# A change to a kernel

A Trainium2 kernel in Tile. Each change is traced through the code before it is run; then its result is given, and at the end why.

## The kernel

This version passes the check below.

~~~python
from contextlib import ExitStack
import concourse.bass as bass
import concourse.tile as tile
from concourse import mybir
from concourse.masks import make_causal_mask, make_identity
from concourse._compat import with_exitstack
F32 = mybir.dt.float32
AF = mybir.ActivationFunctionType
ALU = mybir.AluOpType
AX = mybir.AxisListType
PSUM = bass.MemoryType.PSUM
P = 128
L = 512
E = 256
KC = E // P
H = 16
D = E // H
W = 17
HALO = W // 2
T = L // P
NX = 8
FF = 1024
GB = 2
GT = GB * T
NEG = -3.0e38
EPS = 1e-5
@with_exitstack
def decoder_layer_kernel(
    ctx: ExitStack,
    tc: tile.TileContext,
    x: bass.AP,
    cx: bass.AP,
    wq: bass.AP,
    wkv: bass.AP,
    wwin: bass.AP,
    wout: bass.AP,
    gain: bass.AP,
    shift: bass.AP,
    bwin: bass.AP,
    rwt: bass.AP,
    w1: bass.AP,
    w2: bass.AP,
    out: bass.AP,
):
    nc = tc.nc
    B = x.shape[0]
    groups, b = [], 0
    while b < B:
        groups.append(range(b, min(b + (GB if b else 1), B)))
        b = groups[-1].stop
    cpool = ctx.enter_context(tc.tile_pool(name="const", bufs=1))
    gpool = ctx.enter_context(tc.tile_pool(name="group", bufs=2))
    apool = ctx.enter_context(tc.tile_pool(name="attn", bufs=1))
    spool = ctx.enter_context(tc.tile_pool(name="small", bufs=2))
    wpool = ctx.enter_context(tc.tile_pool(name="weights", bufs=3))
    hpool = ctx.enter_context(tc.tile_pool(name="hidden", bufs=9))
    ps_h = ctx.enter_context(tc.tile_pool(name="ps_h", bufs=2, space=PSUM))
    ps_o = ctx.enter_context(tc.tile_pool(name="ps_o", bufs=2, space=PSUM))
    ps_m = ctx.enter_context(tc.tile_pool(name="ps_m", bufs=4, space=PSUM))
    wall = cpool.tile([P, KC, 3 * E + 2 * H], F32, name="wall")
    nc.sync.dma_start(wall[:, :, 0:E], wq.rearrange("(k p) n -> p k n", p=P))
    nc.sync.dma_start(wall[:, :, E : 3 * E], wkv.rearrange("(k p) n -> p k n", p=P))
    nc.sync.dma_start(wall[:, :, 3 * E :], wwin.rearrange("(k p) n -> p k n", p=P))
    ident = cpool.tile([P, P], F32, name="ident")
    make_identity(nc, ident)
    causal = cpool.tile([P, P], F32, name="causal")
    make_causal_mask(nc, causal, mask_val=-1.0e10)
    eps = cpool.tile([P, 1], F32, name="eps")
    nc.gpsimd.memset(eps, EPS)
    pos = cpool.tile([P, W], F32, name="pos")
    nc.gpsimd.iota(
        pos, [[1, W]], base=-HALO, channel_multiplier=0, allow_small_or_imprecise_dtypes=True
    )
    rel = cpool.tile([P, W], F32, name="rel")
    nc.scalar.activation(rel, pos, AF.Abs)
    rank = cpool.tile([P, NX], F32, name="rank")
    nc.gpsimd.iota(
        rank, [[-1, NX]], base=NX, channel_multiplier=0, allow_small_or_imprecise_dtypes=True
    )
    khalo = cpool.tile([P, T + 2 * HALO, E], F32, name="khalo")
    vhalo = cpool.tile([P, T + 2 * HALO, E], F32, name="vhalo")
    nc.vector.memset(khalo, 0.0)
    nc.gpsimd.memset(vhalo, 0.0)
    gain_sb = cpool.tile([P, 2 * E], F32, name="gain_sb")
    shift_sb = cpool.tile([P, 2 * E], F32, name="shift_sb")
    bwin_sb = cpool.tile([P, 2 * H], F32, name="bwin_sb")
    wout_sb = cpool.tile([P, KC, E], F32, name="wout_sb")
    rwt_sb = cpool.tile([P, KC, NX], F32, name="rwt_sb")
    def load_rest():
        nc.sync.dma_start(bwin_sb, bwin.to_broadcast([P, 2 * H]))
        nc.sync.dma_start(gain_sb, gain.to_broadcast([P, 2 * E]))
        nc.sync.dma_start(shift_sb, shift.to_broadcast([P, 2 * E]))
        nc.sync.dma_start(wout_sb, wout.rearrange("(k p) n -> p k n", p=P))
        nc.sync.dma_start(rwt_sb, rwt.rearrange("(k p) n -> p k n", p=P))
    def transposed(dst, src, by_token):
        for kc in range(KC):
            pt = ps_m.tile([P, L], F32, tag="m", name="pt")
            for t in range(T):
                nc.tensor.transpose(
                    pt[:, t * P : (t + 1) * P], src[:, t, kc * P : (kc + 1) * P], ident
                )
            d = dst[:, kc, :]
            if by_token == "split":
                nc.scalar.copy(
                    d.rearrange("c (t p) -> c t p", t=T), pt.rearrange("c (p t) -> c t p", t=T)
                )
            elif by_token == "merge":
                nc.scalar.copy(
                    d.rearrange("c (p t) -> c p t", t=T), pt.rearrange("c (t p) -> c p t", t=T)
                )
            else:
                nc.scalar.copy(d, pt)
            yield
    def layernorm(a):
        st = spool.tile([P, T, nc.vector.BN_STATS_DIM], F32, tag="st", name="st")
        mv = spool.tile([P, T, nc.vector.BN_AGGR_DIM], F32, tag="mv", name="mv")
        for j in range(T):
            nc.vector.bn_stats(st[:, j, :], a[:, j, :])
            nc.vector.bn_aggr(mv[:, j, :], st[:, j, :])
        rs = spool.tile([P, T], F32, tag="rs", name="rs")
        nc.scalar.activation(rs, mv[:, :, 1], AF.Sqrt, bias=eps)
        nc.vector.reciprocal(rs, rs)
        for j in range(T):
            nc.vector.tensor_scalar(
                a[:, j, :], a[:, j, :], mv[:, j, 0:1], rs[:, j : j + 1], ALU.subtract, ALU.mult
            )
    def spread(halo):
        own = halo[:, HALO : HALO + T, :]
        for by in (-2, -1, 1, 2):
            at = HALO + by * T
            n = P - abs(by)
            cuts = [(0, n)] if n % 14 == 0 else [(0, n - 1), (n - 1, n)]
            for lo, hi in cuts:
                s, d = (lo, lo - by) if by < 0 else (lo + by, lo)
                nc.sync.dma_start(
                    halo[d : d + hi - lo, at : at + T, :], own[s : s + hi - lo, :, :]
                )
    def local_attention(xb):
        xT = apool.tile([P, KC, L], F32, tag="T", name="xT", bufs=3)
        yield from transposed(xT, xb, "split")
        qk = apool.tile([P, T, 2 * E], F32, tag="qk", name="qk")
        wp = spool.tile([P, T, 2 * H], F32, tag="wp", name="wp")
        var = spool.tile([P, T, 2 * H], F32, tag="var", name="var")
        for t in range(T):
            pa = ps_m.tile([P, 2 * E], F32, tag="m", name="pa")
            pb = ps_m.tile([P, E + 2 * H], F32, tag="m", name="pb")
            for kc in range(KC):
                lhs = xT[:, kc, t * P : (t + 1) * P]
                nc.tensor.matmul(
                    pa, lhs, wall[:, kc, 0 : 2 * E], start=(kc == 0), stop=(kc == KC - 1)
                )
            for kc in range(KC):
                lhs = xT[:, kc, t * P : (t + 1) * P]
                nc.tensor.matmul(
                    pb, lhs, wall[:, kc, 2 * E :], start=(kc == 0), stop=(kc == KC - 1)
                )
            nc.scalar.activation(qk[:, t, :], pa, AF.Silu)
            nc.scalar.activation(vhalo[:, HALO + t, :], pb[:, 0:E], AF.Silu)
            nc.vector.tensor_tensor(wp[:, t, :], pb[:, E:], bwin_sb, ALU.add)
            yield
        nc.scalar.activation(wp, wp, AF.Silu)
        spread(vhalo)
        yield
        for t in range(T):
            qt = qk[:, t, :].rearrange("p (h d) -> p h d", d=D)
            mean = spool.tile([P, 2 * H], F32, tag="mean", name="mean")
            nc.vector.tensor_reduce(mean, qt, AX.X, ALU.add)
            nc.vector.scalar_tensor_tensor(
                qt, mean[:, :, None].to_broadcast([P, 2 * H, D]), -1.0 / D, qt, ALU.mult, ALU.add
            )
            sq = apool.tile([P, 2 * E], F32, tag="sq", name="sq", bufs=2)
            nc.scalar.activation(sq, qk[:, t, :], AF.Square)
            nc.vector.tensor_reduce(
                var[:, t, :], sq.rearrange("p (h d) -> p h d", d=D), AX.X, ALU.add
            )
            yield
        nc.scalar.activation(var, var, AF.Sqrt, bias=eps, scale=1.0 / D)
        nc.vector.reciprocal(var, var)
        for t in range(T):
            qt = qk[:, t, :].rearrange("p (h d) -> p h d", d=D)
            nc.vector.tensor_tensor(
                qt, qt, var[:, t, :, None].to_broadcast([P, 2 * H, D]), ALU.mult
            )
            nc.gpsimd.tensor_tensor(qk[:, t, :], qk[:, t, :], gain_sb, ALU.mult)
            nc.gpsimd.tensor_tensor(
                khalo[:, HALO + t, :], qk[:, t, E:], shift_sb[:, E:], ALU.add
            )
            nc.gpsimd.tensor_tensor(
                qk[:, t, 0:E], qk[:, t, 0:E], shift_sb[:, 0:E], ALU.add
            )
            yield
        spread(khalo)
        nc.scalar.activation(wp, wp, AF.Sigmoid)
        width = spool.tile([P, T, H], F32, tag="width", name="width")
        sharp = spool.tile([P, T, H], F32, tag="sharp", name="sharp")
        nc.vector.tensor_scalar(width, wp[:, :, 0:H], float(HALO), 0.5, ALU.mult, ALU.add)
        nc.vector.tensor_scalar(sharp, wp[:, :, H:], 9.5, 0.5, ALU.mult, ALU.add)
        pen = apool.tile([P, T * H, W], F32, tag="s", name="pen", bufs=3)
        full = [P, T * H, W]
        nc.vector.tensor_tensor(
            pen,
            rel[:, None, :].to_broadcast(full),
            width.rearrange("p t h -> p (t h)")[:, :, None].to_broadcast(full),
            ALU.subtract,
        )
        nc.vector.tensor_tensor(
            pen, pen, sharp.rearrange("p t h -> p (t h)")[:, :, None].to_broadcast(full), ALU.mult
        )
        nc.scalar.activation(pen, pen, AF.Sigmoid)
        yield
        HH = H // 2
        C = HH * D
        s = apool.tile([P, T * H, W], F32, tag="s", name="s", bufs=3)
        for t in range(T):
            for c in range(2):
                prod = apool.tile([P, W, C], F32, tag="prod", name="prod", bufs=2)
                nc.vector.tensor_tensor(
                    prod,
                    khalo[:, t : t + W, c * C : (c + 1) * C],
                    qk[:, t, None, c * C : (c + 1) * C].to_broadcast([P, W, C]),
                    ALU.mult,
                )
                nc.vector.tensor_reduce(
                    s[:, t * H + c * HH : t * H + (c + 1) * HH, :],
                    prod.rearrange("p w (h d) -> p h w d", d=D),
                    AX.X,
                    ALU.add,
                )
                yield
        nc.vector.scalar_tensor_tensor(s, pen, -4.0e4, s, ALU.mult, ALU.add)
        top = spool.tile([P, T * H], F32, tag="top", name="top")
        nc.vector.tensor_reduce(top, s, AX.X, ALU.max)
        nc.vector.tensor_tensor(s, s, top[:, :, None].to_broadcast(full), ALU.subtract)
        nc.scalar.activation(s, s, AF.Exp, scale=0.25)
        den = spool.tile([P, T * H], F32, tag="den", name="den")
        nc.vector.tensor_reduce(den, s, AX.X, ALU.add)
        nc.vector.reciprocal(den, den)
        yield
        o = apool.tile([P, T, E], F32, tag="o", name="o")
        for t in range(T):
            for c in range(2):
                prod = apool.tile([P, W, C], F32, tag="prod", name="prod", bufs=2)
                a = s[:, t * H + c * HH : t * H + (c + 1) * HH, :]
                nc.vector.tensor_tensor(
                    prod.rearrange("p w (h d) -> p w h d", d=D),
                    vhalo[:, t : t + W, c * C : (c + 1) * C].rearrange(
                        "p w (h d) -> p w h d", d=D
                    ),
                    a.rearrange("p h w -> p w h")[:, :, :, None].to_broadcast([P, W, HH, D]),
                    ALU.mult,
                )
                nc.vector.tensor_reduce(
                    o[:, t, c * C : (c + 1) * C], prod.rearrange("p w c -> p c w"), AX.X, ALU.add
                )
                yield
        oh = o.rearrange("p t (h d) -> p (t h) d", d=D)
        nc.vector.tensor_tensor(
            oh, oh, den[:, :, None].to_broadcast([P, T * H, D]), ALU.mult
        )
        oT = apool.tile([P, KC, L], F32, tag="T", name="oT", bufs=3)
        yield from transposed(oT, o, "merge")
        for jj in range(T // 2):
            py = ps_m.tile([P, 2, E], F32, tag="m", name="py")
            for j in range(2):
                for kc in range(KC):
                    at = (2 * jj + j) * P
                    nc.tensor.matmul(
                        py[:, j, :],
                        oT[:, kc, at : at + P],
                        wout_sb[:, kc, :],
                        start=(kc == 0),
                        stop=(kc == KC - 1),
                    )
            y = spool.tile([P, 2, E], F32, tag="y", name="y", bufs=1)
            nc.scalar.activation(y, py, AF.Silu)
            xj = xb[:, 2 * jj : 2 * jj + 2, :]
            nc.vector.tensor_tensor(xj, xj, y, ALU.add)
            yield
        layernorm(xb)
        yield
    def cross_attention(xb, c):
        cT = apool.tile([P, KC, L], F32, tag="T", name="cT", bufs=3)
        yield from transposed(cT, c, "keep")
        xT = apool.tile([P, KC, L], F32, tag="T", name="x1T", bufs=3)
        yield from transposed(xT, xb, "keep")
        for j in range(T):
            n = (j + 1) * P
            ps = ps_m.tile([P, L], F32, tag="m", name="ps")
            for kc in range(KC):
                nc.tensor.matmul(
                    ps[:, :n],
                    xT[:, kc, j * P : n],
                    cT[:, kc, :n],
                    start=(kc == 0),
                    stop=(kc == KC - 1),
                )
            nc.vector.tensor_tensor(ps[:, j * P : n], ps[:, j * P : n], causal, ALU.add)
            top = spool.tile([P, 1], F32, tag="xtop", name="xtop")
            nc.vector.tensor_reduce(top, ps[:, :n], AX.X, ALU.max)
            nc.vector.tensor_scalar_mul(top, top, -1.0 / 16.0)
            pr = spool.tile([P, L], F32, tag="pr", name="pr")
            den = spool.tile([P, 1], F32, tag="xden", name="xden")
            nc.scalar.activation(
                pr[:, :n], ps[:, :n], AF.Exp, bias=top, scale=1.0 / 16.0, accum_out=den
            )
            nc.vector.reciprocal(den, den)
            pt = ps_m.tile([P, L], F32, tag="m", name="pt2")
            for i in range(j + 1):
                nc.tensor.transpose(
                    pt[:, i * P : (i + 1) * P], pr[:, i * P : (i + 1) * P], ident
                )
            prT = spool.tile([P, L], F32, tag="prT", name="prT")
            nc.scalar.copy(prT[:, :n], pt[:, :n])
            yield
            po = ps_m.tile([P, E], F32, tag="m", name="po")
            for i in range(j + 1):
                nc.tensor.matmul(
                    po, prT[:, i * P : (i + 1) * P], c[:, i, :], start=(i == 0), stop=(i == j)
                )
            nc.vector.scalar_tensor_tensor(
                xb[:, j, :], po, den, xb[:, j, :], ALU.mult, ALU.add
            )
            yield
        layernorm(xb)
        yield
    def route(xT, rw):
        pr = ps_m.tile([P, T, NX], F32, tag="m", name="pscore")
        for j in range(T):
            for kc in range(KC):
                nc.tensor.matmul(
                    pr[:, j, :],
                    xT[:, kc, j * P : (j + 1) * P],
                    rwt_sb[:, kc, :],
                    start=(kc == 0),
                    stop=(kc == KC - 1),
                )
        full = [P, T, NX]
        def small(name, shape):
            return spool.tile(shape, F32, tag=name, name=name)
        sc = small("sc", full)
        nc.vector.tensor_copy(sc, pr)
        hot, top = [], []
        for n in range(2):
            m = small(f"m{n}", [P, T])
            nc.vector.tensor_reduce(m, sc, AX.X, ALU.max)
            eq = small("eq", full)
            nc.vector.tensor_tensor(eq, sc, m[:, :, None].to_broadcast(full), ALU.is_equal)
            nc.vector.tensor_tensor(eq, eq, rank[:, None, :].to_broadcast(full), ALU.mult)
            first = small("first", [P, T])
            nc.vector.tensor_reduce(first, eq, AX.X, ALU.max)
            oh = small(f"oh{n}", full)
            nc.vector.tensor_tensor(oh, eq, first[:, :, None].to_broadcast(full), ALU.is_equal)
            if n == 0:
                nc.vector.scalar_tensor_tensor(sc, oh, NEG, sc, ALU.mult, ALU.add)
            hot.append(oh)
            top.append(m)
        ex = small("ex", [P, T])
        nc.vector.tensor_tensor(ex, top[1], top[0], ALU.subtract)
        nc.scalar.activation(ex, ex, AF.Exp)
        inv = small("inv", [P, T])
        nc.vector.tensor_scalar_add(inv, ex, 1.0)
        nc.vector.reciprocal(inv, inv)
        nc.vector.tensor_tensor(ex, ex, inv, ALU.mult)
        nc.vector.tensor_tensor(rw, hot[0], inv[:, :, None].to_broadcast(full), ALU.mult)
        nc.vector.tensor_tensor(
            hot[1], hot[1], ex[:, :, None].to_broadcast(full), ALU.mult
        )
        nc.vector.tensor_tensor(rw, rw, hot[1], ALU.add)
    def attend(group, acc, x2T, rw):
        for i, b in enumerate(group):
            xb = acc[:, i * T : (i + 1) * T, :]
            nc.sync.dma_start(xb, x[b].rearrange("(j p) c -> p j c", p=P))
            if b == 0:
                load_rest()
            c = apool.tile([P, T, E], F32, tag="ctx", name="c")
            nc.sync.dma_start(c, cx[b].rearrange("(j p) c -> p j c", p=P))
            yield from local_attention(xb)
            yield from cross_attention(xb, c)
            yield from transposed(x2T[:, :, i, :], xb, "keep")
            route(x2T[:, :, i, :], rw[:, i * T : (i + 1) * T, :])
            yield
    def experts(group, acc, x2T, rw):
        NF = FF // P
        for e in range(NX):
            w1s, w2s = [], []
            for hf in range(2):
                w1h = wpool.tile([P, KC, FF // 2], F32, tag="w1", name="w1h")
                nc.sync.dma_start(w1h, w1[e, hf])
                w1s.append(w1h)
            for hf in range(2):
                w2h = wpool.tile([P, NF // 2, E], F32, tag="w2", name="w2h")
                nc.sync.dma_start(w2h, w2[e, hf])
                w2s.append(w2h)
            for i, b in enumerate(group):
                hs = []
                for fc in range(NF):
                    hf, f = divmod(fc, NF // 2)
                    ph = ps_h.tile([P, L], F32, tag="h", name="ph")
                    for kc in range(KC):
                        nc.tensor.matmul(
                            ph,
                            w1s[hf][:, kc, f * P : (f + 1) * P],
                            x2T[:, kc, i, :],
                            start=(kc == 0),
                            stop=(kc == KC - 1),
                        )
                    h = hpool.tile([P, L], F32, tag="hid", name="h")
                    nc.scalar.activation(h, ph, AF.Gelu)
                    hs.append(h)
                    yield
                for j in range(T):
                    po = ps_o.tile([P, E], F32, tag="o", name="pf")
                    for fc in range(NF):
                        hf, f = divmod(fc, NF // 2)
                        nc.tensor.matmul(
                            po,
                            hs[fc][:, j * P : (j + 1) * P],
                            w2s[hf][:, f, :],
                            start=(fc == 0),
                            stop=(fc == NF - 1),
                        )
                    k = i * T + j
                    nc.vector.scalar_tensor_tensor(
                        acc[:, k, :], po, rw[:, k, e : e + 1], acc[:, k, :], ALU.mult, ALU.add
                    )
                    yield
                if e == NX - 1:
                    a = acc[:, i * T : (i + 1) * T, :]
                    layernorm(a)
                    nc.sync.dma_start(out[b].rearrange("(j p) c -> p j c", p=P), a)
    def group_tiles():
        acc = gpool.tile([P, GT, E], F32, tag="acc", name="acc")
        x2T = gpool.tile([P, KC, GB, L], F32, tag="x2T", name="x2T")
        rw = gpool.tile([P, GT, NX], F32, tag="rw", name="rw")
        return acc, x2T, rw
    cur = group_tiles()
    steps = sum(1 for _ in attend(groups[0], *cur))
    for n, group in enumerate(groups):
        after = groups[n + 1] if n + 1 < len(groups) else ()
        nxt = group_tiles() if after else None
        ahead = attend(after, *nxt) if after else iter(())
        per_step = steps * len(after) / (0.9 * NX * len(group) * (FF // P + T))
        owed = 0.0
        for _ in experts(group, *cur):
            owed += per_step
            while owed >= 1.0:
                next(ahead, None)
                owed -= 1.0
        for _ in ahead:
            pass
        cur = nxt
def kernel(**inputs):
    import numpy as np
    import concourse.bacc as _bacc
    import concourse.tile as _tile
    from concourse import mybir as _mybir
    from concourse.bass_utils import run_bass_kernel_spmd as _run
    a = {k: np.asarray(v) for k, v in inputs.items()}
    half = FF // 2
    given = {
        "x": a["x"],
        "ctx": a["ctx_1024"],
        "wq": a["L0_attn_Wq"],
        "wkv": a["L0_attn_Wkv"],
        "wwin": a["L0_attn_Wwin"],
        "wout": a["L0_attn_Wout"],
        "gain": np.concatenate([np.tile(a["L0_attn_q_g"], H), np.tile(a["L0_attn_k_g"], H)])[None],
        "shift": np.concatenate([np.tile(a["L0_attn_q_b"], H), np.tile(a["L0_attn_k_b"], H)])[None],
        "bwin": a["L0_attn_bwin"][None],
        "rwt": a["L0_ffn_router_w"].T,
        "w1": a["L0_ffn_expert_w1"].reshape(NX, 2, half, KC, P).transpose(0, 1, 4, 3, 2),
        "w2": a["L0_ffn_expert_w2"].reshape(NX, E, 2, half // P, P).transpose(0, 2, 4, 3, 1),
    }
    nc = _bacc.Bacc("TRN2", target_bir_lowering=False, num_devices=1)
    arrays, args = {}, []
    for name, v in given.items():
        v = np.ascontiguousarray(v)
        arrays[f"in_{name}_dram"] = v
        args.append(
            nc.dram_tensor(
                f"in_{name}_dram", v.shape, _mybir.dt.from_np(v.dtype), kind="ExternalInput"
            ).ap()
        )
    args.append(
        nc.dram_tensor("out_0_dram", a["x"].shape, F32, kind="ExternalOutput").ap()
    )
    with _tile.TileContext(nc) as tc:
        decoder_layer_kernel(tc, *args)
    r = _run(nc, [arrays], core_ids=[0])
    return r.results[0]["out_0_dram"]
~~~

## The check

Each version is built for the chip and then run in the instruction-level simulator with its race detector on. The run must end, and the outputs must be finite and agree with the reference within bounds. A version can fail by a data race, a semaphore race, a deadlock, NaN or inf, wrong values, a read of memory that it has not written, or a refusal by the build. The simulator fills memory that was never written with NaN and refuses most reads of bytes that still belong to an earlier tile. Tile gives a tile its slot at its first write; tiles of one tag take their slots in the order in which the code first writes them, while other ready work may be reordered; a deadlock over slots is found when the kernel is built.

## Change 1, to the kernel above

~~~diff
--- before.py
+++ after.py
@@ -20,8 +20,10 @@
 T = L // P
 NX = 8
 FF = 1024
-GB = 2
-GT = GB * T
+TS = 256
+SJ = TS // P
+ROW = E + 1 + NX
+I32 = mybir.dt.int32
 NEG = -3.0e38
 EPS = 1e-5
 @with_exitstack
@@ -44,16 +46,17 @@
 ):
     nc = tc.nc
     B = x.shape[0]
-    groups, b = [], 0
-    while b < B:
-        groups.append(range(b, min(b + (GB if b else 1), B)))
-        b = groups[-1].stop
+    N = B * L
+    tiles_max = (2 * N + NX * (TS - 1)) // TS
+    last = N // TS
     cpool = ctx.enter_context(tc.tile_pool(name="const", bufs=1))
-    gpool = ctx.enter_context(tc.tile_pool(name="group", bufs=2))
+    xpool = ctx.enter_context(tc.tile_pool(name="rows", bufs=2))
+    ypool = ctx.enter_context(tc.tile_pool(name="sorted", bufs=2))
+    dpool = ctx.enter_context(tc.tile_pool(name="dram", bufs=1, space=bass.MemoryType.DRAM))
     apool = ctx.enter_context(tc.tile_pool(name="attn", bufs=1))
     spool = ctx.enter_context(tc.tile_pool(name="small", bufs=2))
-    wpool = ctx.enter_context(tc.tile_pool(name="weights", bufs=3))
-    hpool = ctx.enter_context(tc.tile_pool(name="hidden", bufs=9))
+    wpool = ctx.enter_context(tc.tile_pool(name="weights", bufs=4))
+    hpool = ctx.enter_context(tc.tile_pool(name="hidden", bufs=5))
     ps_h = ctx.enter_context(tc.tile_pool(name="ps_h", bufs=2, space=PSUM))
     ps_o = ctx.enter_context(tc.tile_pool(name="ps_o", bufs=2, space=PSUM))
     ps_m = ctx.enter_context(tc.tile_pool(name="ps_m", bufs=4, space=PSUM))
@@ -76,6 +79,61 @@
     rank = cpool.tile([P, NX], F32, name="rank")
     nc.gpsimd.iota(
         rank, [[-1, NX]], base=NX, channel_multiplier=0, allow_small_or_imprecise_dtypes=True
+    )
+    before = cpool.tile([P, P], F32, name="before")
+    nc.gpsimd.memset(before, 1.0)
+    nc.gpsimd.affine_select(
+        before, before, [[1, P]], ALU.is_gt, 0.0, base=0, channel_multiplier=-1
+    )
+    ones = cpool.tile([P, P], F32, name="ones")
+    nc.gpsimd.memset(ones, 1.0)
+    expert = cpool.tile([P, NX], F32, name="expert")
+    nc.gpsimd.iota(
+        expert, [[1, NX]], base=0, channel_multiplier=0, allow_small_or_imprecise_dtypes=True
+    )
+    region = cpool.tile([P, NX], F32, name="region")
+    nc.gpsimd.iota(
+        region, [[N, NX]], base=0, channel_multiplier=0, allow_small_or_imprecise_dtypes=True
+    )
+    number = cpool.tile([P, tiles_max], F32, name="number")
+    nc.gpsimd.iota(
+        number, [[1, tiles_max]], base=0, channel_multiplier=0,
+        allow_small_or_imprecise_dtypes=True,
+    )
+    slot = cpool.tile([P, SJ], F32, name="slot")
+    nc.gpsimd.iota(
+        slot, [[P, SJ]], base=0, channel_multiplier=1, allow_small_or_imprecise_dtypes=True
+    )
+    nowhere = cpool.tile([P, SJ], F32, name="nowhere")
+    nc.gpsimd.iota(
+        nowhere, [[P, SJ]], base=N, channel_multiplier=1, allow_small_or_imprecise_dtypes=True
+    )
+    token = cpool.tile([P, B * T], F32, name="token")
+    nc.gpsimd.iota(
+        token, [[P, B * T]], base=0, channel_multiplier=1, allow_small_or_imprecise_dtypes=True
+    )
+    zero = cpool.tile([P, NX], F32, name="zero")
+    nc.gpsimd.memset(zero, 0.0)
+    count = cpool.tile([P, NX], F32, name="count")
+    nc.vector.tensor_copy(count, region)
+    done = cpool.tile([P, NX], F32, name="done")
+    nc.vector.memset(done, 0.0)
+    sorted_x = dpool.tile([NX * N + TS, ROW], F32, name="sorted_x")
+    total = dpool.tile([N + TS, E], F32, name="total")
+    FILL = 4
+    blank = cpool.tile([P, FILL * ROW], F32, name="blank")
+    nc.gpsimd.memset(blank, 0.0)
+    NB = N // P // FILL
+    for e in range(NX):
+        nc.scalar.dma_start(
+            sorted_x[e * N : (e + 1) * N, :].rearrange("(p n f) c -> p n (f c)", p=P, f=FILL),
+            blank[:, None, :].to_broadcast([P, NB, FILL * ROW]),
+        )
+    nc.scalar.dma_start(
+        sorted_x[NX * N :, :].rearrange("(p f) c -> p (f c)", p=P), blank[:, 0 : SJ * ROW]
+    )
+    nc.scalar.dma_start(
+        total[N:, :].rearrange("(p f) c -> p (f c)", p=P), blank[:, 0 : SJ * E]
     )
     khalo = cpool.tile([P, T + 2 * HALO, E], F32, name="khalo")
     vhalo = cpool.tile([P, T + 2 * HALO, E], F32, name="vhalo")
@@ -323,7 +381,10 @@
             yield
         layernorm(xb)
         yield
-    def route(xT, rw):
+    def route(xr, b):
+        xb = xr[:, :, 0:E]
+        xT = apool.tile([P, KC, L], F32, tag="T", name="x2T", bufs=3)
+        yield from transposed(xT, xb, "keep")
         pr = ps_m.tile([P, T, NX], F32, tag="m", name="pscore")
         for j in range(T):
             for kc in range(KC):
@@ -335,8 +396,8 @@
                     stop=(kc == KC - 1),
                 )
         full = [P, T, NX]
-        def small(name, shape):
-            return spool.tile(shape, F32, tag=name, name=name)
+        def small(name, shape, dtype=F32):
+            return spool.tile(shape, dtype, tag=name, name=name)
         sc = small("sc", full)
         nc.vector.tensor_copy(sc, pr)
         hot, top = [], []
@@ -354,6 +415,26 @@
                 nc.vector.scalar_tensor_tensor(sc, oh, NEG, sc, ALU.mult, ALU.add)
             hot.append(oh)
             top.append(m)
+        both = small("both", full)
+        nc.vector.tensor_tensor(both, hot[0], hot[1], ALU.add)
+        yield
+        pp = ps_m.tile([P, 2, T * NX], F32, tag="m", name="pplace")
+        bothf = both.rearrange("p t e -> p (t e)")
+        nc.tensor.matmul(pp[:, 0, :], before, bothf, start=True, stop=True)
+        nc.tensor.matmul(pp[:, 1, :], ones, bothf, start=True, stop=True)
+        place = small("place", full)
+        for j in range(T):
+            js = slice(j * NX, (j + 1) * NX)
+            nc.vector.tensor_tensor(place[:, j, :], pp[:, 0, js], count, ALU.add)
+            nc.vector.tensor_tensor(count, pp[:, 1, js], count, ALU.add)
+        to = small("to", [P, 2, T], I32)
+        for n in range(2):
+            at = small("at", full)
+            nc.vector.tensor_tensor(at, place, hot[n], ALU.mult)
+            atr = small("atr", [P, T])
+            nc.vector.tensor_reduce(atr, at, AX.X, ALU.add)
+            nc.vector.tensor_copy(to[:, n, :], atr)
+        yield
         ex = small("ex", [P, T])
         nc.vector.tensor_tensor(ex, top[1], top[0], ALU.subtract)
         nc.scalar.activation(ex, ex, AF.Exp)
@@ -361,94 +442,196 @@
         nc.vector.tensor_scalar_add(inv, ex, 1.0)
         nc.vector.reciprocal(inv, inv)
         nc.vector.tensor_tensor(ex, ex, inv, ALU.mult)
+        rw = xr[:, :, E + 1 :]
         nc.vector.tensor_tensor(rw, hot[0], inv[:, :, None].to_broadcast(full), ALU.mult)
         nc.vector.tensor_tensor(
             hot[1], hot[1], ex[:, :, None].to_broadcast(full), ALU.mult
         )
         nc.vector.tensor_tensor(rw, rw, hot[1], ALU.add)
-    def attend(group, acc, x2T, rw):
-        for i, b in enumerate(group):
-            xb = acc[:, i * T : (i + 1) * T, :]
-            nc.sync.dma_start(xb, x[b].rearrange("(j p) c -> p j c", p=P))
-            if b == 0:
-                load_rest()
-            c = apool.tile([P, T, E], F32, tag="ctx", name="c")
-            nc.sync.dma_start(c, cx[b].rearrange("(j p) c -> p j c", p=P))
-            yield from local_attention(xb)
-            yield from cross_attention(xb, c)
-            yield from transposed(x2T[:, :, i, :], xb, "keep")
-            route(x2T[:, :, i, :], rw[:, i * T : (i + 1) * T, :])
-            yield
-    def experts(group, acc, x2T, rw):
-        NF = FF // P
-        for e in range(NX):
-            w1s, w2s = [], []
-            for hf in range(2):
-                w1h = wpool.tile([P, KC, FF // 2], F32, tag="w1", name="w1h")
-                nc.sync.dma_start(w1h, w1[e, hf])
-                w1s.append(w1h)
-            for hf in range(2):
-                w2h = wpool.tile([P, NF // 2, E], F32, tag="w2", name="w2h")
-                nc.sync.dma_start(w2h, w2[e, hf])
-                w2s.append(w2h)
-            for i, b in enumerate(group):
-                hs = []
-                for fc in range(NF):
-                    hf, f = divmod(fc, NF // 2)
-                    ph = ps_h.tile([P, L], F32, tag="h", name="ph")
-                    for kc in range(KC):
-                        nc.tensor.matmul(
-                            ph,
-                            w1s[hf][:, kc, f * P : (f + 1) * P],
-                            x2T[:, kc, i, :],
-                            start=(kc == 0),
-                            stop=(kc == KC - 1),
-                        )
-                    h = hpool.tile([P, L], F32, tag="hid", name="h")
-                    nc.scalar.activation(h, ph, AF.Gelu)
-                    hs.append(h)
-                    yield
-                for j in range(T):
-                    po = ps_o.tile([P, E], F32, tag="o", name="pf")
-                    for fc in range(NF):
-                        hf, f = divmod(fc, NF // 2)
-                        nc.tensor.matmul(
-                            po,
-                            hs[fc][:, j * P : (j + 1) * P],
-                            w2s[hf][:, f, :],
-                            start=(fc == 0),
-                            stop=(fc == NF - 1),
-                        )
-                    k = i * T + j
-                    nc.vector.scalar_tensor_tensor(
-                        acc[:, k, :], po, rw[:, k, e : e + 1], acc[:, k, :], ALU.mult, ALU.add
+        nc.vector.tensor_copy(xr[:, :, E], token[:, b * T : (b + 1) * T])
+        yield
+        nc.sync.dma_start(
+            total[b * L : (b + 1) * L, :].rearrange("(j p) c -> p j c", p=P), xb
+        )
+        for j in range(T):
+            for n in range(2):
+                nc.gpsimd.indirect_dma_start(
+                    out=sorted_x[:, :],
+                    out_offset=bass.IndirectOffsetOnAxis(ap=to[:, n, j : j + 1], axis=0),
+                    in_=xr[:, j, :],
+                    in_offset=None,
+                )
+        yield
+    def plan(m, all_of_it):
+        def small(name, shape, dtype=F32):
+            return spool.tile(shape, dtype, tag="p_" + name, name=name, bufs=1)
+        have = small("have", [P, NX])
+        nc.vector.tensor_tensor(have, count, region, ALU.subtract)
+        whole_i = small("whole_i", [P, NX], I32)
+        nc.vector.tensor_scalar_add(whole_i, have, float(TS - 1) if all_of_it else 0.0)
+        nc.vector.tensor_single_scalar(
+            whole_i, whole_i, TS.bit_length() - 1, op=ALU.arith_shift_right
+        )
+        whole = small("whole", [P, NX])
+        nc.vector.tensor_copy(whole, whole_i)
+        free = small("free", [P, NX])
+        nc.vector.tensor_tensor(free, whole, done, ALU.subtract)
+        upto = small("upto", [P, NX + 1])
+        nc.vector.memset(upto[:, 0:1], 0.0)
+        nc.vector.tensor_tensor_scan(upto[:, 1:], free, zero, 0.0, ALU.add, ALU.add)
+        full = [P, m, NX]
+        mine = spool.tile(full, F32, tag="mine", name="mine", bufs=2)
+        nc.vector.tensor_tensor(
+            mine[:, :, 1:],
+            upto[:, None, 1:NX].to_broadcast([P, m, NX - 1]),
+            number[:, 0:m, None].to_broadcast([P, m, NX - 1]),
+            ALU.is_le,
+        )
+        e = small("e", [P, m])
+        nc.vector.tensor_reduce(e, mine[:, :, 1:], AX.X, ALU.add)
+        nc.vector.tensor_tensor(
+            mine,
+            expert[:, None, :].to_broadcast(full),
+            e[:, :, None].to_broadcast(full),
+            ALU.is_equal,
+        )
+        start = small("start", [P, NX])
+        nc.vector.tensor_tensor(start, whole, upto[:, 1:], ALU.subtract)
+        pick = small("pick", full)
+        nc.vector.tensor_tensor(pick, mine, start[:, None, :].to_broadcast(full), ALU.mult)
+        at = small("at", [P, m])
+        nc.vector.tensor_reduce(at, pick, AX.X, ALU.add)
+        nc.vector.tensor_tensor(at, at, number[:, 0:m], ALU.add)
+        nc.vector.tensor_scalar(at, at, float(last), float(TS), ALU.min, ALU.mult)
+        nc.vector.tensor_tensor(pick, mine, have[:, None, :].to_broadcast(full), ALU.mult)
+        taken = spool.tile([P, m], F32, tag="taken", name="taken", bufs=2)
+        nc.vector.tensor_reduce(taken, pick, AX.X, ALU.add)
+        nc.vector.tensor_tensor(taken, taken, at, ALU.subtract)
+        where = spool.tile([P, 2, m], I32, tag="where", name="where", bufs=2)
+        nc.vector.tensor_copy(where[:, 0, :], e)
+        nc.vector.scalar_tensor_tensor(
+            where[:, 1, :], e, float(N), at, ALU.mult, ALU.add
+        )
+        nc.vector.tensor_scalar_min(upto, upto, float(m))
+        nc.vector.tensor_tensor(done, done, upto[:, 1:], ALU.add)
+        nc.vector.tensor_tensor(done, done, upto[:, 0:NX], ALU.subtract)
+        return mine, taken, where
+    def attend(b):
+        xr = xpool.tile([P, T, ROW], F32, tag="xr", name="xr")
+        xb = xr[:, :, 0:E]
+        nc.sync.dma_start(xb, x[b].rearrange("(j p) c -> p j c", p=P))
+        if b == 0:
+            load_rest()
+        c = apool.tile([P, T, E], F32, tag="ctx", name="c")
+        nc.sync.dma_start(c, cx[b].rearrange("(j p) c -> p j c", p=P))
+        yield from local_attention(xb)
+        yield from cross_attention(xb, c)
+        yield from route(xr, b)
+    def load_tile(tiles, i):
+        mine, taken, where = tiles
+        e = nc.sync.value_load(where[0:1, 0, i : i + 1], min_val=0, max_val=NX - 1)
+        at = nc.sync.value_load(where[0:1, 1, i : i + 1], min_val=0, max_val=NX * N)
+        xs = ypool.tile([P, SJ, ROW], F32, tag="xs", name="xs")
+        nc.sync.dma_start(
+            xs, sorted_x[bass.ds(at, TS), :].rearrange("(j p) c -> p j c", p=P)
+        )
+        w1s, w2s = [], []
+        for hf in range(2):
+            w1h = wpool.tile([P, KC, FF // 2], F32, tag="w1", name="w1h")
+            nc.sync.dma_start(
+                w1h, w1[bass.ds(e, 1), hf].rearrange("o p k f -> p (o k) f")
+            )
+            w1s.append(w1h)
+        for hf in range(2):
+            w2h = wpool.tile([P, FF // P // 2, E], F32, tag="w2", name="w2h")
+            nc.sync.dma_start(
+                w2h, w2[bass.ds(e, 1), hf].rearrange("o p f c -> p (o f) c")
+            )
+            w2s.append(w2h)
+        to = spool.tile([P, SJ], F32, tag="sto", name="sto")
+        nc.vector.scalar_tensor_tensor(
+            to, slot, taken[:, i : i + 1], nowhere, ALU.is_ge, ALU.mult
+        )
+        nc.vector.tensor_tensor(to, to, xs[:, :, E], ALU.max)
+        toi = spool.tile([P, SJ], I32, tag="toi", name="toi")
+        nc.vector.tensor_tensor(toi, to, nowhere, ALU.min)
+        full = [P, SJ, NX]
+        gate = spool.tile(full, F32, tag="gate", name="gate")
+        nc.vector.tensor_tensor(
+            gate, xs[:, :, E + 1 :], mine[:, None, i, :].to_broadcast(full), ALU.mult
+        )
+        g = spool.tile([P, SJ], F32, tag="g", name="g")
+        nc.vector.tensor_reduce(g, gate, AX.X, ALU.add)
+        xT = ypool.tile([P, KC, TS], F32, tag="xsT", name="xsT")
+        pt = ps_o.tile([P, KC, TS], F32, tag="o", name="pxs")
+        for kc in range(KC):
+            for j in range(SJ):
+                nc.tensor.transpose(
+                    pt[:, kc, j * P : (j + 1) * P], xs[:, j, kc * P : (kc + 1) * P], ident
+                )
+        nc.vector.tensor_copy(xT, pt)
+        return xT, w1s, w2s, toi, g
+    NF = FF // P
+    def hidden(xT, w1s):
+        hs = []
+        for fp in range(NF // 2):
+            ph = ps_h.tile([P, 2, TS], F32, tag="h", name="ph")
+            for u in range(2):
+                hf, f = divmod(2 * fp + u, NF // 2)
+                for kc in range(KC):
+                    nc.tensor.matmul(
+                        ph[:, u, :],
+                        w1s[hf][:, kc, f * P : (f + 1) * P],
+                        xT[:, kc, :],
+                        start=(kc == 0),
+                        stop=(kc == KC - 1),
                     )
-                    yield
-                if e == NX - 1:
-                    a = acc[:, i * T : (i + 1) * T, :]
-                    layernorm(a)
-                    nc.sync.dma_start(out[b].rearrange("(j p) c -> p j c", p=P), a)
-    def group_tiles():
-        acc = gpool.tile([P, GT, E], F32, tag="acc", name="acc")
-        x2T = gpool.tile([P, KC, GB, L], F32, tag="x2T", name="x2T")
-        rw = gpool.tile([P, GT, NX], F32, tag="rw", name="rw")
-        return acc, x2T, rw
-    cur = group_tiles()
-    steps = sum(1 for _ in attend(groups[0], *cur))
-    for n, group in enumerate(groups):
-        after = groups[n + 1] if n + 1 < len(groups) else ()
-        nxt = group_tiles() if after else None
-        ahead = attend(after, *nxt) if after else iter(())
-        per_step = steps * len(after) / (0.9 * NX * len(group) * (FF // P + T))
-        owed = 0.0
-        for _ in experts(group, *cur):
-            owed += per_step
-            while owed >= 1.0:
-                next(ahead, None)
-                owed -= 1.0
-        for _ in ahead:
+            h = hpool.tile([P, 2, TS], F32, tag="hid", name="h")
+            nc.scalar.activation(h, ph, AF.Gelu)
+            hs.append(h)
+            yield hs
+    def back(hs, w2s, toi, g):
+        for j in range(SJ):
+            po = ps_o.tile([P, E], F32, tag="o", name="pf")
+            for fc in range(NF):
+                hf, f = divmod(fc, NF // 2)
+                nc.tensor.matmul(
+                    po,
+                    hs[fc // 2][:, fc % 2, j * P : (j + 1) * P],
+                    w2s[hf][:, f, :],
+                    start=(fc == 0),
+                    stop=(fc == NF - 1),
+                )
+            y = spool.tile([P, E], F32, tag="ye", name="ye", bufs=3)
+            nc.vector.tensor_scalar_mul(y, po, g[:, j : j + 1])
+            nc.gpsimd.indirect_dma_start(
+                out=total[:, :],
+                out_offset=bass.IndirectOffsetOnAxis(ap=toi[:, j : j + 1], axis=0),
+                in_=y,
+                in_offset=None,
+                compute_op=ALU.add,
+            )
+            yield
+    for b in range(B):
+        for _ in attend(b):
             pass
+    m = tiles_max
+    tiles = plan(m, True)
+    ctx.enter_context(tc.manual_schedule(engines={mybir.EngineType.SP}))
+    nxt = load_tile(tiles, 0)
+    for i in range(m):
         cur = nxt
+        for hs in hidden(cur[0], cur[1]):
+            pass
+        if i + 1 < m:
+            nxt = load_tile(tiles, i + 1)
+        for _ in back(hs, *cur[2:]):
+            pass
+    for b in range(B):
+        a = xpool.tile([P, T, E], F32, tag="xr", name="a")
+        nc.sync.dma_start(a, total[b * L : (b + 1) * L, :].rearrange("(j p) c -> p j c", p=P))
+        layernorm(a)
+        nc.sync.dma_start(out[b].rearrange("(j p) c -> p j c", p=P), a)
 def kernel(**inputs):
     import numpy as np
     import concourse.bacc as _bacc
~~~

### Trace

1. Hunks in order.
   - Constants: `GB`, `GT` go; `TS=256`, `SJ=2`, `ROW=265`, `I32` come.
   - Pools: `group` goes; `rows`, `sorted` and a DRAM pool come; `weights` 3 to 4, `hidden` 9 to 5.
   - Constant tiles `before`, `ones`, `expert`, `region`, `number`, `slot`, `nowhere`, `token`, `zero`, `count`, `done`, `blank`; DRAM `sorted_x`, `total`, with zero fills on the scalar queue.
   - `route` ranks tokens, writes `total`, and scatters `xr` rows into `sorted_x`.
   - `plan` builds `mine`, `taken`, `where`.
   - `load_tile`, `hidden`, `back` replace `experts`; tags `xs`, `xsT`, `o`, `h`, `hid`, `w1`, `w2`, `sto`, `toi`, `gate`, `g`, `ye`.
   - The driver runs attention, the plan, the tiles under `manual_schedule` of SP, then the layernorm.

2. Space. B is not printed; take B=8: N=4096 and `tiles_max` = (8192+2040)//256 = 39. Bytes per partition, padded to 32:
   - const: old 54976, new 512+512+32+32+160+32+32+128+96+4256 = 5792, giving 60768.
   - rows 2×4256 = 8512; sorted 2×(2144+2048) = 8384.
   - attn: 12288+8192+4096+13056+17408+4096+4096 = 63232.
   - small: attention and route tags 17280; plan 1792+2496+320+640 = 5248; tile tags 320+3072; 25920.
   - weights 8×4096 = 32768; hidden 5×2048 = 10240.
   The sum is 209824 against about 212,800 (the Trainium skill's SBUF page gives about 208 KiB usable): about 3,000 bytes remain. Each extra batch costs roughly 544 bytes, so this holds to about B=13. PSUM is 2+2+4 banks; `pxs` is 2×256×4 = 2048 bytes, one bank.

3. Does the zero fill cover everything read? Each e writes rows `e*N` to `(e+1)*N` as [P, B, 1060], since `NB = N // P // FILL` = 8. The tail has 256 rows as 128×530. `total[N:]` gets 128×512. `total[0:N]` is written per batch by the sync DMA of `xb`. Nothing stays unwritten.

4. Ranking. `before` keeps 1 where i−p > 0, so `before.T @ both` counts earlier partitions. `place` adds `count`, which starts at `region` = e·N. For j=0 of batch 0, partition 5 choosing expert 2 gets 8192 plus the earlier choosers. `count` then gains the column sum from `ones`, so j=1 continues. `hot` entries are exact 0 or 1 and positions stay below 32768, exact in fp32. Could the two matmuls in bank `pp` disturb each other? Each is a complete group; the second start clears bits, not data, so the values in half 0 survive. Each vector instruction has one PSUM input.

5. Is every column of `xr` written before the scatter? 0..255 by load and attention, 256 by `tensor_copy(xr[:, :, E], token...)`, 257..264 by `rw`. Token is (4b+j)·128+p, matching the `(j p)` layout. One scatter sends 128 rows to distinct places, since each token takes one slot of one expert.

6. Plan. `whole_i` = (have+255) shifted right by 8, an integer ceiling. With counts 300 and 500, `upto` begins 0, 2, 4. Tile 0 has e=0; start = 2−2 = 0, at=0. Tile 1: at=256, taken=44. Tile 2: two bounds... only `upto[1]`=2 is ≤ 2, so e=1; start = 2−4 = −2, at = 0. Tile 3: at=256, taken=244. A tile past the total gets e=7, and at is capped at N, giving row 8N, the blank tail; with a smaller at, the rows lie past expert 7's count and are blank, with taken ≤ 0. `mine[:, :, 0]` is unwritten at first, but the reduction reads `1:` and the full `is_equal` writes it before `pick` reads.

7. Does a dynamic slice leave bounds? at ≤ 8N and `sorted_x` has 8N+256 rows. Expert register ≤ 7. `w1[bass.ds(e, 1), hf]` is [1,P,2,512] and turns into [P,2,512], matching `w1h`; `w2` likewise gives [P,4,256]. Whether the rearrange merges a unit dimension of foreign stride is a builder matter; with o of size 1 the merged pattern is just k.

8. Destination rows in `back`. Live row: compare gives 0, max token gives token, min `nowhere` keeps it. Dead row: `nowhere` wins, N+slot, at most N+255, inside `total`. Indices in one DMA are distinct: one expert holds a token once, dead rows differ by slot. That matters, since the Trainium skill's DMA page says repeated indices lose additions. Dead rows hold zeros, g=0, Gelu(0)=0, so no NaN arises.

9. Is anything unordered between accumulating DMAs? Two tiles can add into the same token row, and the same DMA page warns that overlapping accumulates lose one. Each names `out=total[:, :]`, the whole of a tile whose accesses Tile tracks, so each waits for the preceding one's semaphore. The same tracking orders the fills on scalar, the scatters on gpsimd, and the SP reads of `sorted_x` and `total`. The accumulate is issued from gpsimd, as that page requires.

10. Slots. Order: hidden(i), load(i+1), back(i). `w1`/`w2`: tiles i and i+1 hold 2+2 of 4; load(i+2) comes after back(i), the last reader of `w2` of i. `xs`, `xsT`, `toi`, `g` have two slots under the same order. `hid`: four of five held; the fifth serves hidden(i+1), whose next h waits on back(i), which needs nothing later. `pxs` of i+1 in tag `o` is freed by a copy depending on its transposes and on an `xsT` slot; `pf` follows. At the last trip i=38 no load occurs and back(38) closes. SP in program order waits only on earlier work, such as `where` from the plan and slots released by instructions traced earlier. No cycle forms.

11. PSUM `ph`: u=0's two matmuls finish before u=1 starts, so no open sum is cleared. `hs[fc // 2][:, fc % 2, ...]` maps fc=5 to tile 2, half 1, written as 2·2+1=5. Weights split: fc 5 gives hf=1, f=1 on both sides.

12. Final pass. `a` in tag `xr` is smaller than the slot and is fully loaded from `total`, holding the residual plus both gated experts, then normalized: the previous formula.

13. Forecast: no step leads to a failure. The riskiest access is the repeated accumulate into `total`, closed by the full-tensor output AP and Tile's dependencies, with unique rows from `nowhere`. The remaining risk is the narrow space at an unprinted B and builder treatment of the register slices and `manual_schedule`. A pass is expected.

Verdict before the run: it passes the check (chance of passing: 77 in 100).

### Result

The version passed the check. It also gave the right result on a Trainium2 chip.

## Why change 1 passed

A near version produced NaN or inf:

~~~text
NonfiniteError: sorted_x_132 has 56180 nan elements, 82.8125%
~~~

From that version to this one:

~~~diff
--- before.py
+++ after.py
@@ -121,4 +121,19 @@
     sorted_x = dpool.tile([NX * N + TS, ROW], F32, name="sorted_x")
     total = dpool.tile([N + TS, E], F32, name="total")
+    FILL = 4
+    blank = cpool.tile([P, FILL * ROW], F32, name="blank")
+    nc.gpsimd.memset(blank, 0.0)
+    NB = N // P // FILL
+    for e in range(NX):
+        nc.scalar.dma_start(
+            sorted_x[e * N : (e + 1) * N, :].rearrange("(p n f) c -> p n (f c)", p=P, f=FILL),
+            blank[:, None, :].to_broadcast([P, NB, FILL * ROW]),
+        )
+    nc.scalar.dma_start(
+        sorted_x[NX * N :, :].rearrange("(p f) c -> p (f c)", p=P), blank[:, 0 : SJ * ROW]
+    )
+    nc.scalar.dma_start(
+        total[N:, :].rearrange("(p f) c -> p (f c)", p=P), blank[:, 0 : SJ * E]
+    )
     khalo = cpool.tile([P, T + 2 * HALO, E], F32, name="khalo")
     vhalo = cpool.tile([P, T + 2 * HALO, E], F32, name="vhalo")
~~~

The place where this could most easily break is a padded tile. `load_tile` always reads `TS` = 256 rows of `sorted_x`, while the scatters in `route` write only as many rows of an expert's region as it has tokens. `plan` rounds up with `float(TS - 1)`, so an expert's last tile normally includes rows that no token reached. Surplus tiles read beyond expert 7's count or at the tail.

The near version lacks the `blank` fills. Its message counts 56180 NaN elements, 82.8125%. That makes the access 67840 = 256 × 265 elements, exactly one `xs` load. The NaN part is 212 rows of 265, so 44 rows were written. Which expert it was is not named.

Here the eight fills write `sorted_x[e * N : (e + 1) * N, :]` for every e, and two more write `sorted_x[NX * N :, :]` and `total[N:, :]`. Tile orders them before the scatters and loads on the same DRAM tiles. Padding rows then carry zeros, and `nowhere` sends their results to rows N to N+255 of `total`, which are zeroed and never output.

The deciding rule comes from the check and the message: never-written memory is NaN, and the read is reported. Repeated adds into one row rest on Tile's tracking of `total[:, :]`; the DMA page says an unordered accumulate loses writes.

The trace in hindsight. The forecast was right. Step 3 decided it: it recounted the fills as [P, 8, 1060] per expert plus 128×530 and 128×512 tails, which are the very lines the near version lacks. Steps 6 and 8 close the consumer side, with padded tiles and the `nowhere` rows.

Step 2 rested on a guess, "take B=8", because the input shapes are left out; the result settles that the space suffices for the real B. Step 7 left the unit-dimension rearrange to the builder, and step 13 left `manual_schedule` open; the build and run settle both for this kernel. Step 9 rested on Tile tracking of the indirect output, which the check and the chip run support.

To carry over. When a change replaces dense tiles by fixed-size reads of a scattered DRAM buffer, check that every row a padded or surplus tile can reach is written before the first load, including the tail and the dump rows that padding accumulates into.
